# A change to a kernel

A Trainium2 kernel in raw Bass. Each change is traced through the code before it is run; then its result is given, and at the end why.

## The inputs

From the reference program:

~~~python
kernel_name = 'mk_gnn_ffn_d2_gnn_r8_c04f3a'
~~~

The reference program's inputs, by name, type and shape:

~~~text
x: float32 [1250, 768]
src: int32 [20000]
dst: int32 [20000]
L0_gnn_W0: float32 [768, 768]
L0_gnn_al0: float32 [12, 64]
L0_gnn_ar0: float32 [12, 64]
L0_gnn_b0: float32 [768]
L0_gnn_W1: float32 [768, 768]
L0_gnn_al1: float32 [12, 64]
L0_gnn_ar1: float32 [12, 64]
L0_gnn_b1: float32 [768]
L0_gnn_W2: float32 [768, 768]
L0_gnn_al2: float32 [1, 768]
L0_gnn_ar2: float32 [1, 768]
L0_gnn_b2: float32 [768]
L0_ffn_router_w: float32 [8, 768]
L0_ffn_w1: float32 [8, 256, 768]
L0_ffn_w2: float32 [8, 768, 256]
L1_gnn_W1: float32 [768, 2048]
L1_gnn_a1_src: float32 [4, 512]
L1_gnn_a1_dst: float32 [4, 512]
L1_gnn_b1: float32 [2048]
L1_gnn_W2: float32 [2048, 768]
L1_gnn_a2_src: float32 [1, 768]
L1_gnn_a2_dst: float32 [1, 768]
L1_gnn_b2: float32 [768]
L1_ffn_Wg: float32 [768, 8]
L1_ffn_W1: float32 [8, 768, 384]
L1_ffn_b1: float32 [8, 384]
L1_ffn_W2: float32 [8, 384, 768]
L1_ffn_b2: float32 [8, 768]
~~~

## The kernel

This version passes the check below. Parts that the changes do not touch are left out, as marked.

~~~python
from contextlib import ExitStack
import numpy as np
import concourse.bass as bass
from concourse import mybir
F32 = mybir.dt.float32
BF16 = mybir.dt.bfloat16
I16 = mybir.dt.int16
I32 = mybir.dt.int32
ALU = mybir.AluOpType
ACT = mybir.ActivationFunctionType
AX = mybir.AxisListType
N = 1250
P = 125
T = N // P
HALF = N // 2
HT = T // 2
# ... lines 17 to 19 left out
GROUPS = E // (PER * EP)
C = 768
# ... lines 22 to 29 left out
ST = 128
MAX_TILES = (2 * N) // ST + EX
MIN_TILES = -(-2 * N // ST)
# ... lines 33 to 40 left out
    out, at = [], 0
# ... lines 42 to 47 left out
class Step:
    def __init__(self, eng, sem):
        self.eng, self.sem, self.base, self.k = eng, sem, 0, 0
    def add(self, instruction):
        instruction.then_inc(self.sem, 1)
        self.k += 1
    def wait(self):
        self.eng.wait_ge(self.sem, self.base + self.k)
    def enter(self, i, per_round):
        self.kept = self.base + self.k
        self.base, self.k, self.per = self.kept + i * per_round, 0, per_round
    def leave(self, rounds):
        assert self.k == self.per, (self.k, self.per)
# ... lines 61 to 66 stand in the diff
        self.prep, self.spill, self.add_z = prep, spill, add_z
        self.batched = width == 64
        self.groups = [(g, min(4, k_tiles - g)) for g in range(0, k_tiles, 4)]
        if spill:
            self.chunks = [(h * width, width) for h in range(heads)]
            self.ring = 2
        else:
            self.chunks = [(0, self.F // 2), (self.F // 2, self.F // 2)]
            self.ring = 4 if self.batched else 2
        self.cols = [(0, width + 1)] if self.batched else [(0, width // 2), (width // 2, width // 2 + 1)]
        bias = prep == "elu"
        self.vectors = 48 if bias else 32
        G, NC, of = len(self.groups), len(self.chunks), [(heads + 1) // 2, heads // 2]
        banks = 2 * heads if self.batched else T * heads
        own = not self.batched
        laid = heads - own
# ... lines 83 to 96 stand in the diff
                had, more = before.since[k], before.totals[k]
                self.since[k] = [x + y for x, y in zip(had, more)] if isinstance(had, list) else had + more
        self.el_spread = signals["el_spread"]
        self.r_first = signals["r_first"]
        self.r_spread = signals["r_spread"]
        self.row1_sb = signals["row1_sb"]
        self.row2_sb = signals["row2_sb"]
        self.w_in = signals["w_in"]
        self.v_in = signals["v_in"]
        self.scored = signals["scored"]
# ... lines 107 to 113 left out
        self.x_in = signals["x_in"]
        self.x_free = signals["x_free"]
        self.half_prep = signals["half_prep"]
        self.mid = signals["mid"]
        self.prepped = signals["prepped"]
        self.tp_ready = signals["tp_ready"]
        self.xt_ready = signals["xt_ready"]
        self.zp_ready = signals["zp_ready"]
        self.z_ready = signals["z_ready"]
        self.ones = signals["ones"]
# ... lines 124 to 136 left out
        self.p_ready = signals["p_ready"]
        self.p_free = signals["p_free"]
        self.ag_ready = signals["ag_ready"]
        self.out_done = signals["out_done"]
        self.stored = signals["stored"]
class Moe:
    def __init__(self, name, inner, balanced, bias, sem):
        self.name, self.I, self.IC, self.balanced, self.bias = name, inner, inner // 128, balanced, bias
        s = lambda what, n=1: sem(f"{name}_{what}") if n == 1 else [sem(f"{name}_{what}{i}") for i in range(n)]
        self.c_in = s("c_in")
        self.x_in = s("x_in", 2)
        self.half_prep = s("half_prep")
        self.mid = s("mid")
        self.prepped = s("prepped")
        self.tp_ready = s("tp_ready")
        self.xt_ready = s("xt_ready")
# ... lines 153 to 168 left out
        self.w_in = s("w_in", 2)
# ... lines 170 to 183 left out
        self.stored = s("stored")
def graph_transformer(nc, A, out):
    ctx = ExitStack()
    with ctx:
# ... lines 188 to 194 left out
        AT = sb("edge_counts", [P, T, N], I16)
        MB = sb("no_edge_bias", [P, T, N], BF16)
# ... lines 197 to 202 left out
        small = sb("small", [128, 256])
        ARENA = 38400
        arena = sb("arena", [128, ARENA])
        def carve(at, parts, width):
            assert at + width <= ARENA, (at, width)
            return arena[0:parts, at:at + width]
        P_AT, P_W = 0, 12500
        Z_AT, Z_W = P_AT + P_W, 10260
        S_AT = Z_AT + Z_W
        Z_END = Z_AT + T * (C + 1)
        ACC_AT = S_AT + 2 * N + 6 * HALF
        XN_AT = ACC_AT + T * C
        KEPT_AT = Z_AT + T * 513
# ... lines 216 to 218 left out
        Ph = [carve(P_AT + h * T * HALF, P, T * HALF).rearrange("p (s d) -> p s d", s=T) for h in range(2)]
        psum = ctx.enter_context(nc.psum_tensor("psum", [128, 8 * 512], F32))
        banks = [psum[:, i * 512:(i + 1) * 512] for i in range(8)]
        def dram(name, shape, dt=F32):
            return nc.dram_tensor(name, shape, dt, kind="Internal").ap()
# ... lines 224 to 230 stand in the diff
        by_tile = lambda a: a.rearrange("(t p) f -> p t f", p=P)
        over = lambda row, parts=P: row.partition_broadcast(parts)
        signals = dict(
            w_in=[sem("w_in0"), sem("w_in1")],
            v_in=sem("v_in"),
# ... lines 236 to 241 left out
            scored=sem("scored"),
# ... lines 243 to 248 left out
            x_in=[sem("x_in0"), sem("x_in1")],
            x_free=sem("x_free"),
            half_prep=sem("half_prep"),
            mid=sem("mid"),
            prepped=sem("prepped"),
            tp_ready=sem("tp_ready"),
            xt_ready=sem("xt_ready"),
            zp_ready=sem("zp_ready"),
            z_ready=sem("z_ready"),
            ones=sem("ones"),
# ... lines 259 to 271 left out
            p_ready=sem("p_ready"),
            p_free=sem("p_free"),
            ag_ready=sem("ag_ready"),
            out_done=sem("out_done"),
            stored=[sem("stored0"), sem("stored1")],
# ... lines 277 to 284 left out
        ]:
            layers.append(Gat(*args, signals, layers[-1] if layers else None))
        moes = [Moe("m0", 256, True, False, sem), Moe("m1", 384, False, True, sem)]
        for n, L in enumerate(layers):
            L.W, L.al, L.ar = [(A["L0_gnn_W0"], A["L0_gnn_al0"], A["L0_gnn_ar0"]),
                               (A["L0_gnn_W1"], A["L0_gnn_al1"], A["L0_gnn_ar1"]),
# ... lines 291 to 299 stand in the diff
                L.xin = [carve(XN_AT + u * L.K, P, L.K) for u in range(2)]
                at = YG_AT + YG * 2 * C
            else:
                L.xin = [carve(at + u * L.K, P, L.K) for u in range(2)]
                at += 2 * L.K
# ... lines 305 to 311 stand in the diff
            if L.batched:
                L.prod = carve(at, P, L.F).rearrange("p (h d) -> p h d", h=L.H)
            else:
                L.sjunk = carve(at, P, 384).bitcast(BF16)
            vectors_at = MADE_AT if L.spill else S_AT - 2 * L.F
            L.al_b = [carve(vectors_at + u * L.F, P, L.F).rearrange("p (h d) -> p h d", h=L.H) for u in range(2)]
            at = S_AT
            if L.H > 1:
                L.elb = [carve(at + u * N, P, N) for u in range(2)]
                at += 2 * N
            if L.batched:
                L.erb = [carve(at + u * N, P, N) for u in range(2)]
                at += 2 * N
# ... lines 325 to 327 left out
                L.elt = carve(at, 24, N)
                at += 4 * HALF
                L.rb2 = [carve(at + u * N, P, N) for u in range(2)]
                at += 2 * N
            else:
                L.rb = [carve(at + u * 2 * N, P, 2 * N).rearrange("p (r d) -> p r d", r=2) for u in range(min(2, L.H))]
                at += 2 * N * min(2, L.H)
# ... lines 335 to 338 left out
            if L.H > 1:
                L.junk = carve(at, P, HALF).bitcast(BF16)
                at += HALF
                width = HT * 64 if L.batched else L.D
                L.og = [carve(at + u * width, P, width) for u in range(2)]
# ... lines 344 to 348 left out
            if L.spill:
                L.elt = carve(at, 24, N)
            if L.batched:
                L.z = carve(Z_AT, P, T * L.H * 65).rearrange("p (t h f) -> p t h f", t=T, h=L.H)
                L.z_ones = L.z[:, :, :, 64:65]
            elif L.spill:
                L.zh = [carve(Z_AT + u * T * 513, P, T * 513).rearrange("p (t f) -> p t f", t=T) for u in range(2)]
                held = (L.H - 1) * L.D
                L.stage = [carve(ACC_AT + u * held, P, held).rearrange("p (h f) -> p h f", h=L.H - 1) for u in range(2)]
            else:
                L.z = carve(Z_AT, P, T * (C + 1)).rearrange("p (t f) -> p t f", t=T)
                L.z_ones = L.z[:, :, C:C + 1]
# ... lines 361 to 363 left out
        for n, M in enumerate(moes):
            M.res, M.raw_bias = [(A["x"], A["L0_gnn_b2"]), (x2, A["L1_gnn_b2"])][n]
            layers[2 + 2 * n].moe = M
            M.dst = [x2, out][n]
            M.router = [A["L0_router"], A["L1_ffn_Wg"]][n]
            M.w1, M.w2 = [(A["L0_w1"], A["L0_w2"]), (A["L1_ffn_W1"], A["L1_ffn_W2"])][n]
# ... lines 370 to 381 left out
            assert at <= Z_AT and xt_late + 2 * CK * P <= P_AT + T * HALF
# ... lines 383 to 388 left out
            M.before = carve(Z_END + 3 * C, P, P)
# ... lines 390 to 430 left out
            M.in_row = carve(Z_AT, P, 2 * T * ST).rearrange("p (s k) -> p s k", s=2 * T)
            M.yg = [[carve(YG_AT + (2 * v + k) * C, P, C) for k in range(2)] for v in range(YG)]
        G0 = S_AT
        iota = carve(G0, P, N // 2).bitcast(I16)
        at = G0 + HALF
# ... lines 436 to 452 left out
        oh_s = [carve(at + u * HALF, EP, N // 2).bitcast(BF16) for u in range(PER)]
# ... lines 454 to 458 left out
        a_blk = [carve(at + u * N, P, N) for u in range(2)]
        cuts = split(N, 3)
# ... lines 461 to 464 left out
        v_step = sem("vector_step")
# ... lines 466 to 473 left out
        def graph_sync(e):
            e.dma_start(ident[:, :], A["ident"]).then_inc(gs["in"], 16)
            e.dma_start(iota, over(A["nodes"])).then_inc(gs["in"], 16)
            e.dma_start(lim, A["group_limits"]).then_inc(gs["in"], 16)
            e.dma_start(spread[:, :], A["spread"]).then_inc(gs["in"], 16)
            for j, name in enumerate(("dst", "src")):
                e.dma_start(e_nat[j], A[name].rearrange("(j e) -> j e", j=GROUPS)).then_inc(gs["in"], 16)
        def load_projection(e, L, part):
            rows = slice(part * L.KT // 2, (part + 1) * L.KT // 2)
            e.dma_start(L.w_sb[:, rows, :], L.W.rearrange("(k p) f -> p k f", p=128)[:, rows, :]).then_inc(L.w_in[part], 16)
        def load_vectors(e, L):
            for u, r in enumerate((L.al, L.ar)):
                e.dma_start(L.al_b[u].rearrange("p h d -> p (h d)"), over(r.rearrange("h d -> (h d)"))).then_inc(L.v_in, 16)
            if L.src_bias is not None:
                e.dma_start(L.xbias, over(L.src_bias)).then_inc(L.v_in, 16)
        def load_residual(e, L, M):
# ... lines 490 to 492 left out
            e.dma_start(M.lanes, over(A["lanes"])).then_inc(M.c_in, 16)
            e.dma_start(M.order, over(A["order"])).then_inc(M.c_in, 16)
            e.dma_start(M.steps, over(A["steps"])).then_inc(M.c_in, 16)
            e.dma_start(M.node, A["node_ids"]).then_inc(M.c_in, 16)
            e.dma_start(M.before, A["before"]).then_inc(M.c_in, 16)
            if M.bias:
                e.dma_start(M.b1, A["L1_b1"]).then_inc(M.c_in, 16)
            with e.Fori(0, HT) as i:
                for u in range(2):
                    t = 2 * i + u
                    e.wait_ge(L.out_done, L.since["out_done"] + t + 1)
                    e.dma_start(M.rawt[u], by_tile(M.res)[:, t, :]).then_inc(M.x_in[u], 16)
# ... lines 505 to 510 stand in the diff
                        e.wait_ge(L.x_free, L.since["x_free"] + t + 1)
                        e.dma_start(L.xin[u], by_tile(L.src)[:, t, :]).then_inc(L.x_in[u], 16)
            if L.H == 1:
                load_residual(e, L, L.moe)
                return
# ... lines 516 to 548 left out
            def load_z(h, u):
                e.dma_start(L.zh[u][:, :, 0:L.D], by_tile(z_heads[h, :, :])).then_inc(L.z_in[u], 16)
            if L.batched:
                load_el(0, 0)
            load_el(1, 1)
            if L.batched:
# ... lines 555 to 569 left out
            if L.spill:
                for u in range(2):
                    e.wait_ge(L.spilled[u], L.since["spilled"][u] + 16 * HT)
                e.wait_ge(L.ones, L.since["ones"] + 1)
            load_z(1, 1)
            move_r(1, 1, 0)
            with e.Fori(1, L.H // 2) as i:
                for u in range(2):
# ... lines 578 to 580 left out
                    e.wait_ge(L.p_free, L.since["p_free"] + 2 * h)
# ... lines 582 to 585 left out
        def span(e, M, x):
            return (e.value_load(M.span[0:1, bass.ds(x, 1)], min_val=0, max_val=MAX_TILES),
                    e.value_load(M.span[0:1, bass.ds(x + EX, 1)], min_val=0, max_val=MAX_TILES))
        def all_tiles(e, M):
            return e.value_load(M.span[0:1, 2 * EX - 1:2 * EX], min_val=1, max_val=MAX_TILES)
        def moe_sync(e, M, following):
            def load_w(x, u):
                e.dma_start(M.w1s[u], M.w1[x, :, :].rearrange("(k p) i -> p k i", p=128)).then_inc(M.w_in[u], 16)
                e.dma_start(M.w2s[u], M.w2[x, :, :].rearrange("(k p) f -> p k f", p=128)).then_inc(M.w_in[u], 16)
# ... lines 595 to 598 left out
            if M.bias:
                e.dma_start(M.b2, A["L1_ffn_b2"]).then_inc(M.b2_in, 16)
# ... lines 601 to 613 left out
            if following is not None:
                load_vectors(e, following)
                e.wait_ge(M.w_free, EX - 1)
                apart(e)
                load_projection(e, following, 1)
            store_outputs(EX - 1)
            if following is not None:
# ... lines 621 to 626 left out
                load_projection(e, following, 0)
            for t in range(4):
                e.wait_ge(M.y_done, t + 1)
                e.dma_start(by_tile(M.dst)[:, t, :], M.acc[:, t, :]).then_inc(M.stored, 16)
                if t % 2:
                    e.wait_ge(M.stored, 16 * (t + 1))
            with e.Fori(4, T) as t:
                e.wait_ge(M.y_done, t + 1)
                e.dma_start(by_tile(M.dst)[:, t, :], M.acc[:, t, :]).then_inc(M.stored, 16)
            e.wait_ge(M.stored, 16 * T)
        def previous_stored(e, L):
            for u in range(2):
                e.wait_ge(L.stored[u], L.since["stored"][u] + L.totals["stored"][u])
        def p_is_free(e, L):
            e.wait_ge(L.p_free, L.since["p_free"] + 2 + 2 * L.H)
        def gat_to_gat(e, L, following):
            e.wait_ge(L.p_free, L.since["p_free"] + 2 + 2 * L.H - 1)
            load_projection(e, following, 0)
# ... lines 645 to 651 stand in the diff
            graph_sync(e)
            for part in range(2):
                load_projection(e, layers[0], part)
            e.wait_ge(gs["at_sb"], 3 * T)
            e.wait_ge(gs["bias"], T)
# ... lines 657 to 660 left out
            moe_sync(e, moes[0], layers[3])
            gat_sync(e, layers[3])
            gat_to_gat(e, layers[3], layers[4])
            p_is_free(e, layers[4])
            moe_sync(e, moes[1], None)
# ... lines 666 to 682 stand in the diff
            e.wait_ge(y_clear, 16 * (MAX_TILES - MIN_TILES))
            e.wait_ge(M.c_in, 128 if M.bias else 112)
            for u in range(2):
                e.wait_ge(M.xn_out[u], 16 + 16 * HT)
            e.wait_ge(M.listed, 1)
            at = bass.IndirectOffsetOnAxis(ap=M.rows, axis=0)
# ... lines 689 to 692 left out
            with e.Fori(0, n) as g:
                e.wait_ge(M.xg_in, 16 * g + 16)
                apart(e)
                e.tensor_copy(M.rows, M.list[:, bass.ds(g + 1, 1)]).then_inc(M.rows_ready, 1)
# ... lines 697 to 702 left out
            for t in range(T):
                if t >= YG:
                    e.wait_ge(M.y_done, t - YG + 1)
                for k in range(2):
                    at = bass.IndirectOffsetOnAxis(ap=M.slot_i[:, k * T + t:k * T + t + 1], axis=0)
                    e.indirect_dma_start(M.yg[t % YG][k], None, y_rows[:, :], at).then_inc(M.yg_in[t % YG], 16)
        @block.gpsimd
        def _(e):
# ... lines 711 to 713 left out
            e.sem_inc(L.x_free, 2)
            e.sem_inc(L.p_free, 2)
            e.sem_inc(L.p_ready, 4)
            e.sem_inc(L.scored, 2)
            e.sem_inc(L.out_done, 2)
            with e.Fori(MIN_TILES, MAX_TILES) as g:
                e.dma_start(y_rows.rearrange("(g p) f -> p g f", p=ST)[:, g, :], A["no_outputs"]).then_inc(y_clear, 16)
            for M in moes:
                e.sem_inc(M.xt_ready, 3)
# ... lines 723 to 733 left out
        def graph_tensor(e):
# ... lines 735 to 747 left out
            for b in range(T):
                lo = e.value_load(tab[0:1, b:b + 1], min_val=0, max_val=GROUPS - 1)
                hi = e.value_load(tab[0:1, T + b:T + b + 1], min_val=1, max_val=GROUPS)
                before = e.value_load(tab[0:1, 2 * T + b:2 * T + b + 1], min_val=0, max_val=T * GROUPS)
# ... lines 752 to 756 left out
                with e.Fori(lo, hi) as j:
                    for u in range(PER):
                        e.wait_ge(gs["oh"], PER * (before + j) + u + 1)
# ... lines 760 to 784 left out
        def block_exponents(j):
            mid = (5 + 2 * (j % 2)) * 512
            return psum[0:P, mid - CUT:mid - CUT + HALF]
        def gat_tensor(e, L):
            G, NC = len(L.groups), len(L.chunks)
            def transposes(t, u):
                e.wait_ge(L.prepped, L.since["prepped"] + t + 1)
                for g, (k0, n) in enumerate(L.groups):
                    e.wait_ge(L.xt_ready, L.since["xt_ready"] + G * t + g + 1)
                    for k in range(n):
                        ins = e.transpose(banks[g % 2][:, k * P:(k + 1) * P],
                                          L.xin[u][:, (k0 + k) * 128:(k0 + k + 1) * 128], ident[0:P, 0:P])
                    ins.then_inc(L.tp_ready, 1)
            def project(t, u):
                e.wait_ge(L.xt_ready, L.since["xt_ready"] + 2 + G * (t + 1))
                for c, (at, w) in enumerate(L.chunks):
                    bank = banks[2 + (u * NC + c) % L.ring]
                    e.wait_ge(L.z_ready, L.since["z_ready"] + RING - L.ring + NC * t + c + 1)
                    for k in range(L.KT):
                        ins = e.matmul(bank[0:P, 0:w], L.xt[u][:, k, :], L.w_sb[:, k, at:at + w],
                                       start=(k == 0), stop=(k == L.KT - 1))
                        if c == 0 and k == 0:
                            ins.then_inc(L.x_free, 1)
                    ins.then_inc(L.zp_ready, 1)
            transposes(0, 0)
            for c in range(2):
                e.wait_ge(L.w_in[c], L.since["w_in"][c] + 16)
# ... lines 812 to 815 left out
            def spread_el(tiles):
                for t in tiles:
                    e.wait_ge(L.scored, L.since["scored"] + 2 + t + 1)
                    ins = e.matmul(banks[5 + t // 4][0:P, (t % 4) * P:(t % 4 + 1) * P], L.elr[:, t, 0:1].to_broadcast([P, P]),
                                   ident[0:P, 0:P], start=True, stop=True)
                ins.then_inc(L.el_spread, 1)
            def spread_r(half):
# ... lines 823 to 829 left out
                for d in range(HT):
                    for r in range(2):
                        at = 64 + r * T + half * HT + d
                        o = banks[r][0:P, d * P:(d + 1) * P] if d < 4 else banks[4 + 2 * half + r][0:P, 0:P]
                        ins = e.matmul(o, small[0:P, at:at + 1].to_broadcast([P, P]), ident[0:P, 0:P], start=True, stop=True)
                ins.then_inc(L.r_spread, 1)
            if L.batched:
# ... lines 837 to 848 left out
            for g in range(3 if L.H > 1 else 0):
                if g == 0:
                    e.wait_ge(L.scored, L.since["scored"] + 2 + T)
# ... lines 852 to 857 left out
            def turn_r(h, u):
                e.wait_ge(L.r_ready, L.since["r_ready"] + h + 1)
                before = h if L.batched else h - 1
                if not isinstance(before, int) or before > 0:
                    e.wait_ge(L.rt_sb, L.since["rt_sb"] + before)
                e.transpose(banks[0][0:2 * T, 0:P], small[0:P, 64 + u * 2 * T:64 + (u + 1) * 2 * T], ident[0:P, 0:P]).then_inc(L.rt_ready, 1)
            def aggregate(h, u, i, last):
                if L.spill and not (isinstance(h, int) and h == 0):
                    e.wait_ge(L.z_in[u], L.since["z_in"][u] + 16 * (i + u))
                for half in range(2):
                    for d in range(HT):
                        j = half * HT + d
                        e.wait_ge(L.out_done, L.since["out_done"] + T * h + j + 1)
                        for c, (at, w) in enumerate(L.cols):
                            for s in range(T):
                                if d == 0 and c == 0:
                                    e.wait_ge(L.p_ready, L.since["p_ready"] + 4 + 2 * T * h + half * T + s + 1)
                                ins = e.matmul(banks[2 + 2 * (j % 2) + c][0:P, 0:w], Ph[half][:, s, d * P:(d + 1) * P],
                                               (L.zh[u] if L.spill else L.z)[:, s, at:at + w], start=(s == 0), stop=(s == T - 1))
                        ins.then_inc(L.ag_ready, 1)
# ... lines 878 to 882 left out
                    e.matmul(banks[6][0:1, 0:1], ident[:, 0:1], ident[:, 0:1], start=True, stop=True).then_inc(L.p_free, 1)
# ... lines 884 to 893 left out
            def sum_tile(h, half, d, part):
                if d == 0 and part == 0:
                    e.wait_ge(L.out_done, L.since["out_done"] + 2 * h + half + 1)
                if d == 0:
                    e.wait_ge(L.p_ready, L.since["p_ready"] + 4 + 2 * T * h + half * T + (part + 1) * HT)
# ... lines 899 to 901 left out
                if d == HT - 1 and part == 1:
                    ins.then_inc(L.ag_ready, 1)
                    e.matmul(banks[1][0:1, 0:1], ident[:, 0:1], ident[:, 0:1], start=True, stop=True).then_inc(L.p_free, 1)
# ... lines 905 to 935 left out
        def route_nodes(e, M, t):
            e.wait_ge(M.xt_ready, 3 + 2 * (t + 1))
# ... lines 938 to 941 left out
        def turn_nodes(e, M, t):
            if t == 0:
                e.wait_ge(M.c_in, 128 if M.bias else 112)
            e.wait_ge(M.prepped, t + 1)
            for g in range(2):
                e.wait_ge(M.xt_ready, 2 * t + g + 2)
# ... lines 948 to 950 left out
                ins.then_inc(M.tp_ready, 1)
            if t > 0:
                route_nodes(e, M, t - 1)
        def moe_tensor(e, M):
# ... lines 955 to 974 left out
            def expert(x, u, i):
                e.wait_ge(M.w_in[u], 32 * (i + 1))
# ... lines 977 to 1047 left out
        def gat_scalar(e, L):
            G, NC = len(L.groups), len(L.chunks)
            if L is layers[0]:
                e.sem_inc(L.xt_ready, 2)
                e.sem_inc(L.z_ready, RING)
                e.sem_inc(L.e_ready, 2)
            def mid(t, u):
                e.wait_ge(L.half_prep, L.since["half_prep"] + t + 1)
                if L.prep == "ln":
                    e.activation(small[0:P, 16 + 4 * u + 1:16 + 4 * u + 2], small[0:P, 16 + 4 * u:16 + 4 * u + 1], ACT.Sqrt).then_inc(L.mid, 1)
                else:
                    e.activation(L.low[u], L.low[u], ACT.Exp).then_inc(L.mid, 1)
            def turned(t, u):
                for g, (k0, n) in enumerate(L.groups):
                    e.wait_ge(L.tp_ready, L.since["tp_ready"] + G * t + g + 1)
                    e.activation(L.xt[u][:, k0:k0 + n, :], banks[g % 2][:, 0:n * P].rearrange("p (k n) -> p k n", k=n),
                                 ACT.Copy).then_inc(L.xt_ready, 1)
            def keep(t, u, i):
                for c, (at, w) in enumerate(L.chunks):
                    bank = banks[2 + (u * NC + c) % L.ring]
                    e.wait_ge(L.zp_ready, L.since["zp_ready"] + NC * t + c + 1)
                    if L.spill and c == 1:
                        e.wait_ge(L.scored, L.since["scored"] + t + 1)
                    if L.spill and c == 1 and isinstance(i, int) and i == 0:
                        held = 2 * (u + 1)
                        e.wait_ge(moes[0].stored, 16 * held)
                        e.wait_ge(L.prepped, L.since["prepped"] + held)
# ... lines 1075 to 1106 left out
            if L.spill:
                e.wait_ge(moes[0].stored, 16 * T)
# ... lines 1109 to 1131 left out
            def rows(h, u):
                e.wait_ge(L.rt_ready, L.since["rt_ready"] + h + L.batched)
                e.activation(L.rt[u], banks[0][0:2 * T, 0:P], ACT.Copy).then_inc(L.rt_sb, 1)
            def exps(h, u, i, js):
                for j in js:
                    half, s = j // T, j % T
                    e.wait_ge(L.leaned, L.since["leaned"] + 2 * T * h + j + 1)
                    e.wait_ge(L.p_ready, L.since["p_ready"] + 2 * T * h + j + 3)
                    apart(e)
                    e.activation(L.e[j % 2], L.m[j % 2], ACT.Exp, bias=L.el2[:, s, bass.ds(h, 1)]).then_inc(L.e_ready, 1)
            def relu(h, u, i, j):
# ... lines 1143 to 1146 left out
                e.activation(L.r2[half][0:P, s % 3, :], L.erb[u][:, half * HALF:(half + 1) * HALF], ACT.Relu,
                             bias=L.el8[:, s, bass.ds(h, 1)], scale=1.0 - SLOPE).then_inc(L.relued, 1)
            def exponentials(h, j):
                half, s = j // T, j % T
                if s in ADD_AT:
                    e.wait_ge(L.added, L.since["added"] + ADDS * h + of_vector(j) + 1)
                    src = L.ex[j % 4]
                else:
                    e.wait_ge(L.t_ready, L.since["t_ready"] + TURNS * h + j - of_vector(j) + 1)
                    src = block_exponents(j)
                e.wait_ge(L.p_ready, L.since["p_ready"] + 2 * T * h + j + 1)
                apart(e)
                e.activation(L.ex[j % 4], src, ACT.Exp, bias=L.el2[:, s, bass.ds(h, 1)]).then_inc(L.e_ready, 1)
# ... lines 1160 to 1168 left out
            if L.batched:
# ... lines 1170 to 1190 left out
        def moe_scalar(e, M):
            def root(t, u):
                e.wait_ge(M.half_prep, t + 1)
                e.activation(small[0:P, 16 + 4 * u + 1:16 + 4 * u + 2], small[0:P, 16 + 4 * u:16 + 4 * u + 1], ACT.Sqrt).then_inc(M.mid, 1)
            def keep(t):
                for g in range(2):
                    n = min(4, CK - 4 * g)
                    e.wait_ge(M.tp_ready, 2 * t + g + 1)
                    e.activation(M.xt[t][:, 4 * g:4 * g + n, :],
                                 banks[g][:, 0:n * P].rearrange("p (k n) -> p k n", k=n), ACT.Copy).then_inc(M.xt_ready, 1)
                e.dma_start(by_tile(xn_rows)[:, t, :], M.xn[t % 2]).then_inc(M.xn_out[t % 2], 16)
# ... lines 1202 to 1216 left out
            def expert(x):
                lo, hi = span(e, M, x)
                with e.Fori(lo, hi) as g:
                    if not M.bias:
                        e.wait_ge(M.h_sb, g + 1)
                        apart(e)
                        e.activation(small[0:P, 100:101], M.onesq[:, 0:1], ACT.Silu)
                    e.wait_ge(M.h_ready, g + 1)
                    apart(e)
                    for ci in range(M.IC):
                        src = banks[6][:, ci * ST:(ci + 1) * ST]
                        if M.bias:
                            ins = e.activation(M.ht[:, ci, :], src, ACT.Relu, bias=M.b1[:, bass.ds(x, 1), ci])
                        else:
                            ins = e.activation(M.ht[:, ci, :], src, ACT.Silu)
# ... lines 1232 to 1250 left out
        def graph_vector(e, st):
# ... lines 1252 to 1262 left out
            st.add(e.tensor_scalar(rng[:, 0:T], has, lim[:, 0:1], None, ALU.mult))
            e.tensor_scalar(rng[:, T:2 * T], has, lim[:, 1:2], None, ALU.mult).then_inc(gs["ranges"], 1)
# ... lines 1265 to 1267 left out
            st.add(e.tensor_scalar(row[:, 0:T], banks[6][0:1, 0:T], -1.0, float(GROUPS), ALU.mult, ALU.add))
# ... lines 1269 to 1291 left out
            for b in range(T):
                lo = e.value_load(tab[0:1, b:b + 1], min_val=0, max_val=GROUPS - 1)
                hi = e.value_load(tab[0:1, T + b:T + b + 1], min_val=1, max_val=GROUPS)
                before = e.value_load(tab[0:1, 2 * T + b:2 * T + b + 1], min_val=0, max_val=T * GROUPS)
                with e.Fori(lo, hi) as j:
                    for u in range(PER):
                        e.wait_ge(gs["used"], PER * (before + j) + u + 1)
                        apart(e)
                        e.tensor_scalar(oh_d[u], iota[:, b * P:(b + 1) * P], e_t[:, 0, u, bass.ds(j, 1)], None, ALU.is_equal)
                        e.tensor_scalar(oh_s[u], iota, e_t[:, 1, u, bass.ds(j, 1)], None, ALU.is_equal).then_inc(gs["oh"], 1)
# ... lines 1302 to 1305 left out
        def graph_bias(e, b):
            e.wait_ge(gs["blk_sb"], b + 1)
            e.wait_ge(gs["at_ready"], 3 * (b + 1))
            e.tensor_scalar(MB[:, b, :], a_blk[b % 2], 0.0, NONE, ALU.is_equal, ALU.mult).then_inc(gs["bias"], 1)
        def add_loops(e):
            for t in range(T):
                e.tensor_tensor(AT[:, t, t * P:(t + 1) * P], AT[:, t, t * P:(t + 1) * P], ident[0:P, 0:P], ALU.add)
                e.tensor_tensor(MB[:, t, t * P:(t + 1) * P], MB[:, t, t * P:(t + 1) * P], noti[:, :], ALU.mult).then_inc(gs["loops"], 1)
        def norm_a(e, st, x, u, done):
            apart(e)
            stats = small[0:P, 0:12].rearrange("p (a b) -> p a b", a=2)
# ... lines 1317 to 1320 left out
            st.add(e.bn_aggr(small[0:P, 24 + 2 * u:26 + 2 * u], stats))
            st.wait()
            e.tensor_scalar(small[0:P, 16 + 4 * u:16 + 4 * u + 1], small[0:P, 25 + 2 * u:26 + 2 * u], EPS, None, ALU.add).then_inc(done, 1)
        def norm_b(e, st, o, x, u, root, root_at, done):
            e.wait_ge(root, root_at)
            inv = small[0:P, 16 + 4 * u + 2:16 + 4 * u + 3]
            st.add(e.reciprocal(inv, small[0:P, 16 + 4 * u + 1:16 + 4 * u + 2]))
            st.wait()
# ... lines 1329 to 1335 stand in the diff
                    x = moes[0].acc[:, t, :]
                    add_outputs(e, st, moes[0], t)
                    e.wait_ge(moes[0].y_done, t + 1)
                    norm_a(e, st, x, u, L.half_prep)
# ... lines 1340 to 1347 stand in the diff
                    return
                st.add(e.tensor_tensor(x, x, L.xbias, ALU.add))
                st.wait()
                e.tensor_scalar(L.low[u], x, 0.0, None, ALU.min).then_inc(L.half_prep, 1)
                e.wait_ge(L.mid, L.since["mid"] + t + 1)
                e.scalar_tensor_tensor(out=x, in0=L.low[u], scalar=-1.0, in1=x, op0=ALU.add, op1=ALU.max).then_inc(L.prepped, 1)
            def score(t, u):
                e.wait_ge(L.z_ready, L.since["z_ready"] + RING + len(L.chunks) * (t + 1))
                if not L.batched:
                    for h in range(L.H):
                        zt = L.z[:, t, 0:C] if not L.spill else L.stage[u][:, h - 1, :] if h else L.zh[0][:, t, 0:L.D]
                        for r in range(2):
                            st.wait()
                            apart(e)
                            ins = e.tensor_tensor_reduce(L.sjunk[:, 0:L.D], zt, L.al_b[r][:, h, :], 1.0, 0.0, ALU.mult, ALU.add,
# ... lines 1363 to 1365 left out
                    ins.then_inc(L.scored, 1)
                    e.wait_ge(L.scored, L.since["scored"] + 2 + t + 1)
                    return
                zt = L.z[:, t, :, 0:64]
                for r in range(2):
                    st.wait()
                    st.add(e.tensor_tensor(L.prod, zt, L.al_b[r], ALU.mult))
                    st.wait()
                    ins = e.tensor_reduce(L.elr[:, t, r * L.H:(r + 1) * L.H], L.prod, AX.X, ALU.add)
                    if r == 0:
                        st.add(ins)
                ins.then_inc(L.scored, 1)
                e.wait_ge(L.scored, L.since["scored"] + 2 + t + 1)
            prep(0, 0, 0)
            prep(1, 1, 0)
            if L.batched:
                with e.Fori(0, HT - 1) as i:
                    st.enter(i, 6 + (8 if L.prep == "ln" else 2))
                    for u in range(2):
                        prep(2 * i + 2 + u, u, i + 1)
                        score(2 * i + u, u)
                    st.leave(HT - 1)
# ... lines 1388 to 1391 left out
            mx = small[0:P, 32:32 + T]
            v = [small[0:P, 44:44 + T], small[0:P, 54:54 + T]]
            part = [small[0:P, 128:128 + T], small[0:P, 138:138 + T], mx]
            def max_part(g, tiles):
                e.wait_ge(L.el_spread, L.since["el_spread"] + g + 1)
                n = min(4, T - 4 * g) * P
                for t in tiles:
                    st.wait()
                    apart(e)
# ... lines 1401 to 1406 stand in the diff
                max_part(1, range(T))
            score(T - 1, 1)
            st.add(e.tensor_scalar(L.el2, L.elr[:, :, 0:L.H], SLOPE, None, ALU.mult))
            e.tensor_scalar(L.el8, L.elr[:, :, 0:L.H], 1.0 - SLOPE, None, ALU.mult).then_inc(L.scaled, 1)
            e.wait_ge(L.scaled, L.since["scaled"] + 1)
            def max_tile(h, u, i, t):
                if t == 0:
                    e.wait_ge(L.elb_in[u], L.since["elb_in"][u] + 16 * (i + (1 if L.batched else u)))
# ... lines 1415 to 1417 left out
            def max_end(h, u):
                er = L.elr[:, :, bass.ds(L.H + h, 1)].rearrange("p t o -> p (t o)")
                r = small[0:P, 64 + u * 2 * T:64 + (u + 1) * 2 * T]
                st.wait()
                st.add(e.scalar_tensor_tensor(out=mx, in0=mx, scalar=0.5 * NONE, in1=mx, op0=ALU.is_ge, op1=ALU.mult))
# ... lines 1423 to 1425 left out
                st.add(e.scalar_tensor_tensor(out=v[1], in0=v[0], scalar=SLOPE, in1=v[0], op0=ALU.mult, op1=ALU.max))
                st.wait()
                st.add(e.tensor_tensor(r[:, 0:T], er, v[1], ALU.subtract))
                e.scalar_tensor_tensor(out=r[:, T:2 * T], in0=er, scalar=SLOPE, in1=v[1], op0=ALU.mult, op1=ALU.subtract).then_inc(L.r_ready, 1)
            def max_end_half(half):
# ... lines 1431 to 1433 left out
                r1, r2 = [small[0:P, 64 + r * T + half * HT:64 + r * T + (half + 1) * HT] for r in range(2)]
                st.wait()
                for g in range(2):
                    st.add(e.tensor_tensor(m, m, part[g][:, own], ALU.max))
                    st.wait()
                st.add(e.scalar_tensor_tensor(out=m, in0=m, scalar=0.5 * NONE, in1=m, op0=ALU.is_ge, op1=ALU.mult))
# ... lines 1440 to 1442 left out
                st.add(e.scalar_tensor_tensor(out=b, in0=a, scalar=SLOPE, in1=a, op0=ALU.mult, op1=ALU.max))
                st.wait()
                st.add(e.tensor_tensor(r1, er, b, ALU.subtract))
                e.scalar_tensor_tensor(out=r2, in0=er, scalar=SLOPE, in1=b, op0=ALU.mult, op1=ALU.subtract
# ... lines 1447 to 1465 left out
            def weights(h, j):
                half, s = j // T, j % T
                if s == 0:
                    e.wait_ge(L.p_free, L.since["p_free"] + 2 * h + half + 1)
                e.wait_ge(L.e_ready, L.since["e_ready"] + 2 + 2 * T * h + j + 1)
                counts = AT[:, s, half * HALF:(half + 1) * HALF]
                if L.batched:
                    e.scalar_tensor_tensor(out=Ph[half][:, s, :], in0=L.ex[j % 4], scalar=2.0, in1=counts,
                                           op0=ALU.min, op1=ALU.mult).then_inc(L.p_ready, 1)
# ... lines 1475 to 1482 stand in the diff
                    o = L.og[half][:, 0:HT * 64].rearrange("p (t f) -> p t f", t=HT)
                    st.add(e.tensor_scalar(rd.rearrange("p (t o) -> p t o", o=1), sums[:, :, 64:65], TINY, None, ALU.max))
# ... lines 1485 to 1494 stand in the diff
                    e.wait_ge(L.ag_ready, L.since["ag_ready"] + T * h + j + 1)
                    last = banks[2 + 2 * (j % 2) + 1][0:P, 0:L.cols[1][1]]
                    den = last[:, L.cols[1][1] - 1:L.cols[1][1]]
                    st.add(e.tensor_scalar(rd[:, 0:1], den, TINY if L.add_z else 1e-16, None, ALU.max if L.add_z else ALU.add))
                    st.wait()
                    st.add(e.reciprocal(rd[:, 1:2], rd[:, 0:1]))
                    st.wait()
                    if L.H > 1:
                        e.wait_ge(L.stored[j % 2], L.since["stored"][j % 2] + 16 * (HT * h + j // 2))
                    for c, (at, w) in enumerate(L.cols):
                        w -= c
                        src = banks[2 + 2 * (j % 2) + c][0:P, 0:w]
                        if L.H == 1:
                            ins = e.scalar_tensor_tensor(out=L.moe.acc[:, j, at:at + w], in0=src, scalar=rd[:, 1:2],
                                                         in1=L.moe.rawt[j % 2][:, at:at + w], op0=ALU.mult, op1=ALU.add)
                        else:
                            ins = e.tensor_scalar(L.og[j % 2][:, at:at + w], src, rd[:, 1:2], None, ALU.mult)
                    ins.then_inc(L.out_done, 1)
            def ready_nodes(j):
# ... lines 1514 to 1517 left out
                e.wait_ge(M.x_in[u], 16 * (j // 2 + 1))
# ... lines 1519 to 1523 left out
            def norm_nodes(j):
                M, u = L.moe, j % 2
                x = M.acc[:, j, :]
                e.wait_ge(L.out_done, L.since["out_done"] + 2 + j + 1)
                norm_a(e, st, x, u, M.half_prep)
                if 1 < j + 1 < T:
                    ready_nodes(j + 1)
                e.wait_ge(M.xt_ready, 2 * j + 1)
                e.wait_ge(M.xn_out[u], 16 * (j // 2 + 1))
                norm_b(e, st, M.xn[u], x, u, M.mid, j + 1, M.prepped)
            def add_r2(h, u, i, j):
# ... lines 1535 to 1538 left out
                e.wait_ge(L.p_ready, L.since["p_ready"] + 2 * T * h + j + 1)
# ... lines 1540 to 1559 left out
            FIN = 3 if L.batched else 2 * HT
            if L.batched:
# ... lines 1562 to 1564 left out
            else:
# ... lines 1566 to 1568 left out
                if L.spill:
                    st.add(e.memset(L.zh[0][:, :, L.D:L.D + 1], 1.0))
                    e.memset(L.zh[1][:, :, L.D:L.D + 1], 1.0).then_inc(L.ones, 1)
                copy_row2(0)
            FINISH_AT = {3: [0], 7: [1], T - 1: range(2, HT)} if L.H > 1 else {3: [0], 7: [1]}
            def head(h, u, first, last, i):
                at = 0
                lean(h, u, i, 0)
                for j in range(2 * T):
# ... lines 1578 to 1587 left out
                    before, half = (h, 0) if j >= T else (None if first else h - 1, 1)
                    if before is not None and j % T in FINISH_AT:
                        finish(before, half, FINISH_AT[j % T])
                        if L.H == 1 and j % T == 3:
                            ready_nodes(1)
            if L.batched:
# ... lines 1594 to 1619 left out
        def add_outputs(e, st, M, t):
            e.wait_ge(M.yg_in[t % YG], 32 * (t // YG + 1))
            a = M.acc[:, t, :]
            for k in range(2):
                ins = e.scalar_tensor_tensor(out=a, in0=M.yg[t % YG][k], scalar=M.gate[k][:, t:t + 1], in1=a, op0=ALU.mult, op1=ALU.add)
# ... lines 1625 to 1628 left out
        def moe_vector(e, st, M):
            g, flat, col = M.g, M.gflat, M.col
            wide = lambda c: c.rearrange("p (t o) -> p t o", o=1).to_broadcast([P, T, EX])
            order = M.order.rearrange("p (o e) -> p o e", o=1).to_broadcast([P, T, EX])
# ... lines 1633 to 1643 left out
            e.tensor_tensor(g[1], g[0], wide(col[2]), ALU.mult).then_inc(M.probs, 1)
            e.wait_ge(M.probs, 1)
            def pick(p, taken):
                step(e.tensor_reduce(col[0], p, AX.X, ALU.max))
                step(e.tensor_tensor(g[2], p, wide(col[0]), ALU.is_equal))
                step(e.tensor_tensor(g[2], g[2], order, ALU.mult))
# ... lines 1650 to 1652 left out
            step(e.scalar_tensor_tensor(out=flat[4], in0=flat[3], scalar=-2.0, in1=flat[1], op0=ALU.mult, op1=ALU.add))
# ... lines 1654 to 1663 left out
            most = -(-N // ST)
            above = M.above[:, 0:EX * most].rearrange("p (e k) -> p e k", e=EX)
            step(e.tensor_tensor(above, n.rearrange("p (e o) -> p e o", o=1).to_broadcast([P, EX, most]),
                                 M.steps[:, 0:most].rearrange("p (o k) -> p o k", o=1).to_broadcast([P, EX, most]), ALU.is_gt))
# ... lines 1668 to 1675 left out
            step(e.tensor_scalar(first, first, float(ST), None, ALU.mult))
            step(e.tensor_tensor(g[2], g[2], first.rearrange("p (o e) -> p o e", o=1).to_broadcast([P, T, EX]), ALU.add))
            for k, taken in enumerate((g[3], g[5])):
                step(e.tensor_tensor(g[4], g[2], taken, ALU.mult))
                step(e.tensor_reduce(M.slot[:, k * T:(k + 1) * T], g[4], AX.X, ALU.add))
            wide_s = lambda a, n: a.rearrange("p (s o) -> p s o", o=1).to_broadcast([P, 2 * T, n])
            wide_k = lambda a, n: a.rearrange("p (o k) -> p o k", o=1).to_broadcast([P, 2 * T, n])
# ... lines 1683 to 1685 left out
            step(e.tensor_scalar(M.tile, M.tile, float(ST), None, ALU.mult))
# ... lines 1687 to 1695 left out
            if M.balanced:
# ... lines 1697 to 1705 left out
                e.tensor_tensor(g[6], g[0], wide(col[1]), ALU.mult).then_inc(M.gates, 1)
            else:
                e.tensor_tensor(g[6], g[7], g[1], ALU.mult).then_inc(M.gates, 1)
# ... lines 1709 to 1772 left out
~~~

## The check

Each version is built for the chip and then run in the instruction-level simulator with its race detector on. The run must end, and the outputs must be finite and agree with the reference within bounds. A version can fail by a data race, a semaphore race, a deadlock, NaN or inf, wrong values, a read of memory that it has not written, or a refusal by the build. The simulator fills memory that was never written with NaN and refuses most reads of bytes that still belong to an earlier tile.

## Change 1, to the kernel above

~~~diff
--- before.py
+++ after.py
@@ -61,6 +61,7 @@
         self.base, self.k = self.kept + rounds * self.per, 0
 class Gat:
     def __init__(self, name, heads, width, k_tiles, prep, spill, add_z, signals, before):
+        self.inner = before if before is not None and before.batched else None
         self.name, self.H, self.D, self.KT = name, heads, width, k_tiles
         self.F = heads * width
         self.K = k_tiles * 128
@@ -83,14 +84,14 @@
         of_dma = [n - own * (u == 0) for u, n in enumerate(of)]
         told = 0 if heads == 1 else 1
         self.totals = dict(
-            w_in=[16] * 2, v_in=self.vectors, scored=T, x_in=[16 * HT * (not spill)] * 2, x_free=T, half_prep=T, mid=T, prepped=T, tp_ready=G * T, xt_ready=G * T,
+            w_in=[16] * 2, v_in=self.vectors, scored=T, x_in=[16 * HT * (not spill and self.inner is None)] * 2, x_free=T, half_prep=T, mid=T, prepped=T, tp_ready=G * T, xt_ready=G * T,
             zp_ready=NC * T, z_ready=NC * T, ones=1, spilled=[16 * HT * spill] * 2, elt_ready=3 * told, elt_sb=3 * told, scaled=1, el_out=16 * told,
             elb_in=[16 * n for n in of_dma], r_ready=heads, rt_ready=laid, rt_sb=laid, r_out=[16 * n for n in of_dma],
             el_spread=3 * own, r_first=own, r_spread=2 * own, row1_sb=2 * own, row2_sb=2 * own,
             rb_in=[16 * n * own for n in of_dma], relued=2 * T * heads * self.batched, t_ready=TURNS * heads * self.batched,
             added=ADDS * heads * self.batched, rb2_in=[16 * n * self.batched for n in of],
             er_in=[16 * n * self.batched for n in of], r2_in=[48 * heads * self.batched] * 2, z_in=[16 * n * spill for n in of_dma], e_ready=2 * T * heads, leaned=2 * T * heads * (not self.batched),
-            p_ready=2 * T * heads, p_free=2 * heads, ag_ready=banks, out_done=banks, stored=[8 * banks * (heads > 1)] * 2)
+            p_ready=2 * T * heads, p_free=2 * heads, ag_ready=banks, out_done=banks, stored=[8 * banks * (heads > 1 and not self.batched)] * 2)
         self.since = {k: [0, 0] if isinstance(v, list) else 0 for k, v in self.totals.items()}
         if before is not None:
             for k in self.totals:
@@ -224,7 +225,7 @@
         el_rows = dram("el_rows", (24, N))
         r_rows = dram("r_rows", (12, 2 * T, P))
         z_heads = dram("z_heads", (4, N, 512))
-        raw = [dram(f"raw{i}", (N, C)) for i in range(2)] + [None, dram("raw3", (N, 2048)), None]
+        raw3 = dram("raw3", (N, 2048))
         x2 = dram("x2", (N, C))
         xn_rows = dram("xn_rows", (N, C))
         y_rows = dram("y_rows", (MAX_TILES * ST, C))
@@ -291,9 +292,9 @@
                                (A["L0_gnn_W2"], A["L0_gnn_al2"], A["L0_gnn_ar2"]),
                                (A["L1_gnn_W1"], A["L1_gnn_a1_src"], A["L1_gnn_a1_dst"]),
                                (A["L1_gnn_W2"], A["L1_gnn_a2_src"], A["L1_gnn_a2_dst"])][n]
-            L.src = [A["x"], raw[0], raw[1], x2, raw[3]][n]
+            L.src = [A["x"], None, None, None, raw3][n]
             L.src_bias = [None, A["L0_gnn_b0"], A["L0_gnn_b1"], None, A["L1_gnn_b1"]][n]
-            L.dst = raw[n]
+            L.dst = raw3
             L.w_sb = carve(P_AT, 128, L.KT * L.F).rearrange("p (k f) -> p k f", k=L.KT)
             at = S_AT
             if L.spill:
@@ -305,7 +306,7 @@
             if L.prep == "elu":
                 L.low = [carve(at + u * L.K, P, L.K) for u in range(2)]
                 at += 2 * L.K
-                L.xbias = carve(at, P, L.K)
+                L.xbias = carve(Z_AT + T * 12 * 65 if L.inner is not None else at, P, L.K)
                 at += L.K
             L.xt = [carve(at + u * L.KT * P, 128, L.KT * P).rearrange("p (k n) -> p k n", k=L.KT) for u in range(2)]
             at += 2 * L.KT * P
@@ -505,6 +506,7 @@
         def gat_sync(e, L):
             if not L.spill:
                 load_vectors(e, L)
+            if not L.spill and L.inner is None:
                 with e.Fori(0, HT) as i:
                     for u in range(2):
                         t = 2 * i + u
@@ -645,7 +647,8 @@
             if following.KT * following.F > T * HALF:
                 p_is_free(e, L)
             load_projection(e, following, 1)
-            previous_stored(e, L)
+            if following.inner is None:
+                previous_stored(e, L)
             gat_sync(e, following)
         @block.sync
         def _(e):
@@ -666,17 +669,12 @@
         def gat_gpsimd(e, L):
             def store(h):
                 for half in range(2):
-                    if L.batched:
-                        e.wait_ge(L.out_done, L.since["out_done"] + 2 + 2 * h + half + 1)
-                        e.dma_start(by_tile(L.dst)[:, half * HT:(half + 1) * HT, bass.ds(h * 64, 64)],
-                                    L.og[half][:, 0:HT * 64].rearrange("p (t f) -> p t f", t=HT)).then_inc(L.stored[half], 16)
-                        continue
                     for d in range(HT):
                         j = half * HT + d
                         e.wait_ge(L.out_done, L.since["out_done"] + 2 + T * h + j + 1)
                         e.dma_start(by_tile(L.dst)[:, j, bass.ds(h * L.D, L.D)],
                                     L.og[j % 2][:, 0:L.D]).then_inc(L.stored[j % 2], 16)
-            if L.H > 1:
+            if L.spill:
                 with e.Fori(0, L.H) as h:
                     store(h)
         def moe_gpsimd(e, M):
@@ -1329,7 +1327,7 @@
             e.tensor_scalar(o, x, small[0:P, 24 + 2 * u:25 + 2 * u], inv, ALU.subtract, ALU.mult).then_inc(done, 1)
         def gat_vector(e, st, L):
             e.wait_ge(L.v_in, L.since["v_in"] + L.vectors)
-            if not L.spill:
+            if L.batched or L.inner is None and not L.spill:
                 e.memset(L.z_ones, 1.0).then_inc(L.ones, 1)
             def prep(t, u, i):
                 if L.spill:
@@ -1340,8 +1338,17 @@
                     e.wait_ge(L.x_free, L.since["x_free"] + t + 1)
                     norm_b(e, st, L.xin[u], x, u, L.mid, L.since["mid"] + t + 1, L.prepped)
                     return
+                x = L.xin[u]
+                if L.inner is not None:
+                    e.wait_ge(L.x_free, L.since["x_free"] + t + 1)
+                    by_head = lambda a: a.rearrange("p (h d) -> p h d", d=64)
+                    st.add(e.tensor_tensor(by_head(x), L.inner.z[:, t, :, 0:64], by_head(L.xbias), ALU.add))
+                    st.wait()
+                    e.tensor_scalar(L.low[u], x, 0.0, None, ALU.min).then_inc(L.half_prep, 1)
+                    e.wait_ge(L.mid, L.since["mid"] + t + 1)
+                    e.scalar_tensor_tensor(out=x, in0=L.low[u], scalar=-1.0, in1=x, op0=ALU.add, op1=ALU.max).then_inc(L.prepped, 1)
+                    return
                 e.wait_ge(L.x_in[u], L.since["x_in"][u] + 16 * (i + 1))
-                x = L.xin[u]
                 if L.prep == "ln":
                     norm_a(e, st, x, u, L.half_prep)
                     norm_b(e, st, x, x, u, L.mid, L.since["mid"] + t + 1, L.prepped)
@@ -1401,6 +1408,8 @@
                     st.add(e.tensor_tensor_reduce(L.sjunk[:, 0:n], banks[5 + g][0:P, 0:n], MB[:, t, 4 * g * P:4 * g * P + n], 1.0, -3.0e38,
                                                   ALU.add, ALU.max, part[g][:, t:t + 1]))
             if not L.batched:
+                if L.inner is not None:
+                    e.memset(L.z_ones, 1.0).then_inc(L.ones, 1)
                 max_part(0, range(T))
             score(T - 2, 0)
             if not L.batched:
@@ -1475,8 +1484,9 @@
                     return
                 e.scalar_tensor_tensor(out=Ph[half][:, s, :], in0=L.e[j % 2], scalar=2.0,
                                        in1=counts, op0=ALU.min, op1=ALU.mult).then_inc(L.p_ready, 1)
-            rd = small[0:P, 110:110 + HT]
+            rds = [small[0:P, 110 + half * HT:110 + (half + 1) * HT] for half in range(2)]
             def finish(h, half, tiles=range(HT)):
+                rd = rds[half if L.batched else 0]
                 if L.batched:
                     e.wait_ge(L.ag_ready, L.since["ag_ready"] + 2 * h + half + 1)
                     sums = banks[2 + half][0:P, 0:HT * 65].rearrange("p (t f) -> p t f", t=HT)
@@ -1485,10 +1495,14 @@
                     st.wait()
                     st.add(e.reciprocal(rd, rd))
                     st.wait()
-                    e.wait_ge(L.stored[half], L.since["stored"][half] + 16 * h)
-                    st.add(e.tensor_tensor(o, sums[:, :, 0:64], rd.rearrange("p (t o) -> p t o", o=1).to_broadcast([P, HT, 64]), ALU.mult))
-                    st.wait()
-                    e.tensor_tensor(o, o, L.z[:, half * HT:(half + 1) * HT, h, 0:64], ALU.add).then_inc(L.out_done, 1)
+                    e.tensor_tensor(o, sums[:, :, 0:64], rd.rearrange("p (t o) -> p t o", o=1).to_broadcast([P, HT, 64]),
+                                    ALU.mult).then_inc(L.out_done, 1)
+                    if half == 0:
+                        return
+                    e.wait_ge(L.out_done, L.since["out_done"] + 2 + 2 * h + 2)
+                    for part in range(2):
+                        zh = L.z[:, part * HT:(part + 1) * HT, h, 0:64]
+                        st.add(e.tensor_tensor(zh, L.og[part][:, 0:HT * 64].rearrange("p (t f) -> p t f", t=HT), zh, ALU.add))
                     return
                 for d in tiles:
                     j = half * HT + d
~~~

### Trace

1. The hunks, in order.
- `Gat.__init__`: new `self.inner`, the previous layer if it is batched.
- `totals`: `x_in` becomes 0 for layers with an inner; `stored` becomes 0 for batched layers.
- DRAM: `raw[0]` and `raw[1]` go, `raw3` stays. `L.src` and `L.dst` are reassigned.
- `L.xbias` moves to `Z_AT + 7800` where there is an inner.
- `gat_sync`: no `xin` loads for an inner layer. `gat_to_gat`: no `previous_stored`.
- `gat_gpsimd`: batched stores removed; only the spill layer stores.
- `gat_vector`: the `z_ones` memset is conditional; `prep` has a new branch reading `L.inner.z`; a late memset serves the unbatched layer.
- `finish`: two `rd` slices; the product goes to `og` with `out_done`; after half 1, both halves are added into `L.z`.

2. Which layers change? Layers 0 and 1 are batched (width 64, H = 12). Layers 1 and 2 therefore have an inner; layers 3 and 4 have none, since layer 2 has width 768 and layer 3 has width 512. `src` is `None` for layers 1, 2 and 3; the loads that use it are guarded by `not L.spill and L.inner is None`. Layer 3 is spill and its `prep` takes `moes[0].acc`.

3. Semaphore totals. `x_in` is now raised only in layers 0 and 4, 16*5 per slot each, so layer 4's `since` is 80 and matches. `stored` is raised only in layer 3: 4 heads * 5 tiles * 16 = 320 per slot; `8 * banks` = 8*40 = 320. Layer 4 still gets `previous_stored`. The counts agree.

4. Space for `xbias`. Batched `z` is 10*12*65 = 7800 floats. `xbias` is 7800..8568. `al_b` starts at 10260 - 1536 = 8724. There is no overlap. Layer 2's `z` ends at 7690. In layer 2 the MoE buffers that `load_residual` fills lie above `Z_END` = 7690. `M.before` is at 7690 + 2304 = 9994, inside `al_b`, so its load already has to follow the scores, which follow every `prep`. The gate lines of `load_residual` are left out.

5. Does removing `previous_stored` expose memory? It guarded the rows in DRAM and `og` against the stores. Both stores are gone for layers 0 and 1. `load_vectors` for the next layer comes after `p_free` reaches since+2+2*12-1, long after the old `al_b` and `xbias` reads.

6. `xin` is now written by VectorE at `S_AT`. The old contents there are `elb` (0..2500), and `low` runs over part of `erb[0]`. Relu on ScalarE reads `erb`; its last results were consumed before the last `ag_ready`, which `finish` awaits. For reuse, `wait_ge(L.x_free, since + t + 1)` starts two ahead: t = 0 and 1 pass at once, t = 2 needs tile 0's first projection matmul, which follows its transposes in PE order. That line closes reuse.

7. Layer 1 overwrites `z` in place: ScalarE's `keep(t)` waits `zp_ready`, after the transposes, after `prepped`, after the read of `inner.z[:, t]`. In layer 2 the row pitch is 769 against 780. Tile t's write ends at 769(t+1)-1, below 780(t+1), so it never reaches unread row t+1. At t = 9 the write ends at 7689. Safe.

8. `z_ones` for layer 2: column 768 of each 769-wide row would hit unread inner data if written early. It is written after the loop, whose last two trips prep tiles 8 and 9. Each `prep` waits for its add before going on. Layer 1's early memset writes ones over ones at unchanged addresses, after the last `ag_ready`. No wait on `ones` in TensorE is printed.

9. Step counts. Batched `finish` used to add 3 to `st`; now half 0 adds 2 and half 1 adds 2 + 2 = 4. A non-first head runs `finish(h-1, 0)` and `finish(h-1, 1)`: 6, equal to 2*FIN. In the prep loop the elu branch adds 1 per tile, as before, so 6 + 2 holds.

10. Inside `finish`: `out_done` rises with the product. PSUM bank 2 + half has been read by then, so TensorE may reuse it. Before the additions, `wait_ge(out_done, since + 2 + 2h + 2)` needs both products of head h: for h = 0 it is 4, from 2 initial plus 2. `og` and both `rds` slices are thus ordered. The next head's `og[0]` write comes after that `finish`'s `st.wait()`, which covers the additions.

11. Is `z` head h still being read when modified? Both halves' `ag_ready` have been met, and TensorE then reads head h+1, disjoint 65-float blocks. Whether columns 115..120 of `small` serve something else is not printed in full; no printed user touches them.

12. Who orders the final `st.add(e.tensor_tensor(zh, ...))` against the next layer's first read? For h = 11 the additions write `z[:, 0:10, 11, 0:64]` and `finish` returns without `st.wait()`. The next `gat_vector` runs `wait_ge(L.v_in, ...)`, for layer 1 the memset, then `prep(0, 0, 0)`. That does `wait_ge(L.x_free, since + 1)`, already met by the initial 2, then `st.add(e.tensor_tensor(by_head(x), L.inner.z[:, 0, :, 0:64], ...))`. Its own `st.wait()` comes only after this read.

13. Could another wait cover it? `v_in` is raised by DMAs gated on `p_free`, which TensorE raises without knowing of the additions. `x_free` comes from projections. Neither follows `v_step`. The Trainium skill's VectorE page says that the pipeline drain does not make a same-engine read-after-write safe without a semaphore, though one intervening op removed the staleness measured there. An op does stand between the part 0 addition and the read, but that is an observation of values, not an ordering. The kernel itself waits on its own engine after each such write, for instance `e.wait_ge(L.scaled, ...)` right after raising it. Before the change the last `finish` wrote `og`, read only by DMA, so no trailing wait was needed. The batched tail (lines 1594 to 1619) and the vector driver are left out; a wait there would close this, but no printed line does.

14. Operand legality: `zh` takes a runtime `h`, as the old read did; the [P, 5, 64] and [P, 12, 64] shapes match, all fp32 in SBUF. Nothing to refuse.

15. Weighing: counts, addresses and cross-engine handoffs hold. The riskiest access is the first read of `L.inner.z` by `prep(0)` in layers 1 and 2, following head 11's addition on VectorE with no printed wait. The forecast is a data race there, first at the start of layer 1, with some doubt because the tail is unseen.

Verdict before the run: it fails with a data race (chance of passing: 40 in 100).

### Result

The version failed with a data race.

~~~text
RaceCondition: Single-core race (core 0)
READ(arena) without proper synchronization with prior op WRITE(arena) which is DVE instruction #1250, but this READ is only synchronized with DVE instructions through #1249.
Prior Instruction I-14240 : DVE TensorTensor wait:S[out_done]>=26 out=[dt.float32@arena_set+13215:[[38400, 125], [780, 5], [1, 64]]] in=[dt.float32@arena_set+37135:[[38400, 125], [1, 320]], dt.float32@arena_set+13215:[[38400, 125], [780, 5], [1, 64]]] op=AluOpType.add  update:S[vector_step]++1
Current Instruction I-14245 : DVE TensorTensor wait:S[x_free]>=11 out=[dt.float32@arena_set+22760:[[38400, 125], [1, 768]]] in=[dt.float32@arena_set+12500:[[38400, 125], [65, 12], [1, 64]], dt.float32@arena_set+20300:[[38400, 125], [1, 768]]] op=AluOpType.add  update:S[vector_step]++1
~~~

## Trying a fix

Step 12. I-14240 is head 11's `part` 0 addition at 13215 = `Z_AT` + 11*65; I-14245 is layer 1's `prep(0, 0, 0)` reading at 12500. Its `x_free` >= 11 does not cover #1250. A wait on `vector_step` is needed there; layer 2 enters identically.

~~~diff
--- before.py
+++ after.py
@@ -1384,4 +1384,6 @@
                 ins.then_inc(L.scored, 1)
                 e.wait_ge(L.scored, L.since["scored"] + 2 + t + 1)
+            if L.inner is not None:
+                st.wait()
             prep(0, 0, 0)
             prep(1, 1, 0)
~~~

Both additions raise `vector_step`, so `st.wait()` before the first `prep` covers parts 0 and 1 in layers 1 and 2. It adds no increment, so the loop counts stay as they were, and it waits only for earlier instructions, so it cannot deadlock. The remaining risk is a second fault behind the first: columns 115 to 120 of `small`, the late `z_ones` memset, or the left-out gates of the loads over `xbias`. Those look sound in the printed lines. Chance of passing: 82 in 100.

The patched version passed the check.

The pass confirms that `st.wait()` before `prep(0, 0, 0)` supplies the missing order in the simulator; the patched version was not run on a chip. It cures the fault and keeps the whole change. A `st.wait()` after the additions in `finish` is another place, but it would wait for every head. The `rds`, `z_ones` and `xbias` hunks were not tested alone. The second `rds` slice is `small[0:P, 115:120]`, which is columns 115 to 119, not 115 to 120.

## Why change 1 failed

The deciding rule is the message's: program order on VectorE does not order a read after a write. The Trainium skill's VectorE page agrees that the drain does not make this safe.

Chip harm is unclear: the part 1 addition and layer 1's `z_ones` memset stand between the pair, and that page reports one intervening op as having removed the staleness it measured. That is a measurement, not an ordering.

The trace in hindsight. The forecast of the trace was right, and steps 12 and 13 decided it. Recounted, these hold: 8*40 = 320, 7800 + 768 = 8568, 7690 + 2304 = 9994, 2 + 4 = 6 steps, 769*10 - 1 = 7689. In step 7, though, that last float of each row is the `z_ones` column; the 768 projected columns of tile t end one float earlier, at 7688 for t = 9, so the step's bound is one too high and its conclusion stands.

The doubt about the left-out batched tail is settled: no wait there covers the additions. Steps 4 and 11 leaned in part on left-out lines for the `M.before` load and other users of `small`; the patched version's pass meets no objection there in the simulator. No second fault was named.

To carry over. When a result that used to leave through DMA is instead kept in SBUF and read by the same VectorE queue in the next phase, check that a semaphore wait or an explicit drain stands between the last write of the old phase and the first read of the new one; a wait counts only if it cannot pass before that write has completed.
